# A change to a kernel

A Trainium2 kernel in raw Bass. Each change is traced through the code before it is run; then its result is given, and at the end why.

## The inputs

From the reference program:

~~~python
kernel_name = 'mk_prb_d1_jaxref_r4_476f96'
~~~

The reference program's inputs, by name, type and shape:

~~~text
L0_attn_u: float32 [1, 2048, 512]
L0_attn_in_proj_w: float32 [2320, 512]
L0_attn_conv_w: float32 [1280, 4]
L0_attn_conv_b: float32 [1280]
L0_attn_dt_bias: float32 [16]
L0_attn_A_log: float32 [16]
L0_attn_D_skip: float32 [16]
L0_attn_norm_w: float32 [1024]
L0_attn_out_proj_w: float32 [512, 1024]
L0_ffn_w_gate_router: float32 [8, 512]
L0_ffn_w_gate_proj: float32 [8, 192, 512]
L0_ffn_w_up_proj: float32 [8, 192, 512]
L0_ffn_w_down_proj: float32 [8, 512, 192]
~~~

## The kernel

This version passes the check below. Parts that the changes do not touch are left out, as marked.

~~~python
from contextlib import ExitStack
import concourse.bass as bass
from concourse import mybir
ALU = mybir.AluOpType
ACT = mybir.ActivationFunctionType
AX = mybir.AxisListType
F32 = mybir.dt.float32
F32R = mybir.dt.float32r
BF16 = mybir.dt.bfloat16
U32 = mybir.dt.uint32
I32 = mybir.dt.int32
SIZES = {F32: 4, F32R: 4, BF16: 2, U32: 4, I32: 4}
# ... lines 13 to 15 left out
INNER, STATE, HEADS, HD, TAPS = 1024, 128, 16, 64, 4
XB = INNER // P
CB = XB + 2
E, F = 8, 192
FH = F // 2
T = TOKENS // P
# ... lines 22 to 65 left out
def need(eng, semaphore, n):
    if n > 0:
        eng.wait_ge(semaphore, n)
# ... lines 69 to 76 left out
def block(nc, x, w_in, w_dtr, w_out, conv_w_in, conv_b_in, dt_bias, a_log, d_skip_in, norm_w_in, w_gu, w_down, ident_in,
          tri_in, row_in, part_in, sel_in, tab_in, out):
    with ExitStack() as ctx:
        def sem(name):
            return ctx.enter_context(nc.semaphore(name))
# ... lines 82 to 136 left out
        carry = sb("carry", [P, XB, 2, HD])
# ... lines 138 to 180 left out
        with ExitStack() as scan_banks:
# ... lines 182 to 184 left out
            pxb = [pb(f"pxb{i}", [P, 4, P]) for i in range(2)]
# ... lines 186 to 203 left out
        pad_out, tab_in_s = sem("pad_out"), sem("tab_in")
# ... lines 205 to 216 left out
        w_hi, w_lo, wo_done = sem("w_hi"), sem("w_lo"), sem("wo_done")
        in_full, inx_free, inz_free, tz_done = sem("in_full"), sem("inx_free"), sem("inz_free"), sem("tz_done")
        halo, tap, ctap, txd, xs_done = sem("halo"), sem("tap"), sem("ctap"), sem("txd"), sem("xs_done")
        bc_in = [sem(f"bc_in{i}") for i in range(2)]
        e2_in, res_in = sem("e2_in"), sem("res_in")
        btr, btok_done, xtr, xdt_done = sem("btr"), sem("btok_done"), sem("xtr"), sem("xdt_done")
        dsub, dec_done, seg, me = sem("dsub"), sem("dec_done"), sem("seg"), sem("me")
        e2_done, cbt, cbm_done, m_done, xdd_done = sem("e2_done"), sem("cbt"), sem("cbm_done"), sem("m_done"), sem("xdd_done")
        st, yoff, ydiag, ye, yd = sem("st"), sem("yoff"), sem("ydiag"), sem("ye"), sem("yd")
        cdec, cadd, yadd, ygate = sem("cdec"), sem("cadd"), sem("yadd"), sem("ygate")
        last_add, last_gate, ysqd, tree = sem("last_add"), sem("last_gate"), sem("ysqd"), sem("tree")
        op, ss, var_done, rstd_done = sem("op"), sem("ss"), sem("var_done"), sem("rstd_done")
        o_done, o_out = sem("o_done"), sem("o_out")
        route_sem, e1, b1, picks_done, pos_done, pos_read = (sem("route"), sem("e1"), sem("b1"), sem("picks_done"),
                                                             sem("pos_done"), sem("pos_read"))
        eidx_done, who_done, part_done, place_done, tok_done = sem("eidx_done"), sem("who_done"), sem("part_done"), sem("place_done"), sem("tok_done")
# ... lines 233 to 239 stand in the diff
        h_hi, h_lo, down, y_done = sem("h_hi"), sem("h_lo"), sem("down"), sem("y_done")
        y_out, may_add = [sem(f"y_out{i}") for i in range(2)], sem("may_add")
        x_g = x.rearrange("(q t p) d -> q p t d", p=P, t=2)
        xn_g = xn_d[0:TOKENS, :].rearrange("(q t p) d -> q p t d", p=P, t=2)
        x_t = x.rearrange("(t p) d -> t p d", p=P)
        out_t = out[0:TOKENS, :].rearrange("(t p) d -> t p d", p=P)
        cs_rows = cs_d.rearrange("(g t) h l -> g (t h) l", t=2)
        def x_of(q):
            return xfirst[q] if q < 2 else xin[q % 2]
        def columns(n):
            convolved, i = PAIRS[n]
            at = (2 * i + (0 if convolved else CB)) * P
            return slice(at, at + 2 * P)
        def slot_part(e, at, n, rows=P):
            return ew[0:rows, e, at:at + n]
        def gu_hi(e):
# ... lines 256 to 258 left out
        def d_hi(e):
            return slot_part(e, 2 * GU, DW, FH)
        def d_lo(e):
            return slot_part(e, 2 * GU + DW, DW, FH)
        def heads(vec, c):
            return vec[c][:, :].rearrange("p (a b) -> p b a", a=2).unsqueeze(3).broadcast_to([P, XB, 2, HD])
        def by_twos(eng, body, first):
            with eng.Fori((first - 1) // 2, (J - 3) // 2) as i:
                body(i * 2 + 1, 1, i)
                body(i * 2 + 2, 0, i + 1)
            for j in range(J - 2, J):
                body(j, j % 2, j // 2)
        def sync(sp):
            def load_x(q):
                need(sp, in_full, NP * (q - 1))
                sp.dma_start(x_of(q)[:, :, :], x_g[q]).then_inc(x_in[q % 2], 16)
            def load_w(n):
                sp.dma_start(w_as_read[:, n, 1, :, :], w_in[:, :, columns(n)]).then_inc(w_raw[n], 16)
            def store_xn(q):
                sp.wait_ge(xn_done, 2 * q + 2)
                sp.dma_start(xn_g[q], x_of(q)[:, :, :]).then_inc(xn_out[q % 2], 16)
            def store_rows(q):
                sp.wait_ge(rows_copied, q + 1)
                sp.dma_start(cs_rows[q], rows_sb).then_inc(cs_out, 16)
            def load_decays(t):
                sp.wait_ge(cs_out, 16 * (t // 2 + 1))
# ... lines 285 to 291 stand in the diff
                                 ).then_inc(e2_in, 16)
            def load_res(t):
                need(sp, o_done, t)
                sp.dma_start(res[:, :], x_t[t]).then_inc(res_in, 16)
            def store(t):
                sp.wait_ge(o_done, t + 1)
                sp.dma_start(out_t[t], o[:, :]).then_inc(o_out, 16)
            load_x(0)
            sp.dma_start(ident[:, :], ident_in).then_inc(ident_in_s, 16)
            load_x(1)
            sp.dma_start(wr_raw[:, :, :], w_dtr).then_inc(wr_in, 16)
            load_w(FIRST[0])
            load_w(FIRST[1])
            sp.dma_start(sel[:, :], sel_in).then_inc(sel_in_s, 16)
            sp.dma_start(bias_bc[:, :], dt_bias.broadcast_to([P, HEADS])).then_inc(dt_in, 16)
            sp.dma_start(a_bc[:, :], a_log.broadcast_to([P, HEADS])).then_inc(dt_in, 16)
# ... lines 308 to 311 left out
                           (norm_w[:, :], norm_w_in)):
                sp.dma_start(to, of).then_inc(c_in, 16)
            for n in range(4, NP):
                load_w(FIRST[n])
            store_xn(0)
            sp.dma_start(row[:, :], row_in.broadcast_to([P, ROW_N])).then_inc(row_in_s, 16)
            sp.dma_start(part[:, :], part_in).then_inc(row_in_s, 16)
            store_xn(1)
            store_rows(0)
            load_decays(0)
            sp.dma_start(wo[:, :, :], w_out).then_inc(wo_in, 16)
            load_decays(1)
            load_decays2(1)
            load_res(0)
            for t in range(T):
# ... lines 327 to 335 stand in the diff
                if c == 0 and g + 1 < G:
                    store_rows(g + 1)
                if t == T - 1:
                    sp.wait_ge(tok_done, 1)
                    load_expert(sp, 3)
                    load_expert(sp, 4)
# ... lines 342 to 348 stand in the diff
            load_expert(sp, 5)
            store(T - 1)
            sp.wait_ge(ss, T)
            load_expert(sp, 6)
            load_expert(sp, 7)
            sp.wait_ge(o_out, 16 * T)
            def may(j, par, r):
                if static(j, 1, 2):
                    sp.wait_ge(y_out[1 - par], 16)
                else:
                    sp.wait_ge(y_out[1 - par], sp.value_load(landed[0:1, bass.ds(j, 1)], min_val=16, max_val=8 * J + 16))
                sp.sem_inc(may_add, 1)
            sp.wait_ge(eidx_done, 3)
            for j in range(1, J):
                may(j, j % 2, j // 2)
        def load_expert(eng, e):
            eng.dma_start(gu_lo(e).bitcast(F32), w_gu[e].rearrange("p k n -> p (k n)")).then_inc(ew_in[e], 16)
            eng.dma_start(d_lo(e).bitcast(F32), w_down[e].rearrange("p k n -> p (k n)")).then_inc(ew_in[e], 16)
        def gpsimd(pool):
# ... lines 368 to 388 left out
            def factor(t):
                pool.wait_ge(var_done, t + 1)
                need(pool, o_done, t)
                pool.tensor_tensor(rstd[:, :], var[:, :], nhalf[:, 0:1], ALU.pow).then_inc(rstd_done, 1)
            for t in range(T):
                g, c = t // 2, t % 2
                if t < T - 1:
                    pool.wait_ge(xdt_done, 2 * t + 2)
                    pool.wait_ge(dec_done, t + 1)
                    need(pool, st, t)
                    pool.tensor_tensor(xdd[:, :, :, :], xdt[:, :, :, :], heads(dec, c), ALU.mult).then_inc(xdd_done, 1)
                if c == 0 and g + 2 < G:
                    root(g + 2)
                if 0 < t < T - 1:
                    sums(t - 1)
                if t == T - 1:
                    factor(t - 1)
                if t == T - 1:
                    break
                if t:
                    pool.wait_ge(yoff, 2 * t)
# ... lines 410 to 415 stand in the diff
                    pool.tensor_tensor(y[:, :, :], y[:, :, :], e2[:, :, :], ALU.add).then_inc(yadd, 1)
                    pool.wait_ge(yadd, t)
                pool.wait_ge(inz_free, NZ * (g + 1))
                pool.tensor_tensor(y[:, :, :], y[:, :, :], zs[g % 2][:, :, c * P:(c + 1) * P], ALU.mult).then_inc(ygate, 1)
            def gather(j):
                if j >= 2:
                    pool.wait_ge(gtr, j - 1 + CR)
                pool.indirect_dma_start(xg[j % 2][:, :], None, xn_d,
                                        bass.IndirectOffsetOnAxis(ap=idx[:, j:j + 1], axis=0)
                                        ).then_inc(xg_in[j % 2], 16)
            def add_rows(j):
                pool.wait_ge(y_done, j + 1 + CR)
                if j == 0:
                    pool.wait_ge(o_out, 16 * T)
                else:
                    pool.wait_ge(may_add, j)
                if j >= 2:
                    pool.wait_ge(y_out[j % 2], 16 * (j // 2))
                pool.indirect_dma_start(out, bass.IndirectOffsetOnAxis(ap=idx[:, j:j + 1], axis=0),
                                        yo[j % 2][:, :], None, compute_op=ALU.add).then_inc(y_out[j % 2], 16)
            pool.wait_ge(idx_done, 1)
            pool.wait_ge(pad_out, 64)
            pool.wait_ge(in_full, NP * G)
            for i in range(2):
                pool.wait_ge(xn_out[i], 16 * (G // 2))
            for j in range(4):
                gather(j)
            factor(T - 1)
            for j in range(1, J + 2):
                if j + 3 < J:
# ... lines 446 to 455 stand in the diff
            act.wait_ge(ew_in[e], 32)
            act.copy(gu_hi(e), gu_lo(e).bitcast(F32)).then_inc(gu_hi_done, 1)
        def down_high(act, e):
            act.copy(d_hi(e), d_lo(e).bitcast(F32)).then_inc(d_hi_done, 1)
        def gate_up_low(dve, e):
            dve.wait_ge(gu_hi_done, e + 1)
            dve.tensor_tensor(gu_lo(e), gu_lo(e).bitcast(F32), gu_hi(e).bitcast(F32), ALU.subtract
                              ).then_inc(gu_lo_done, 1)
        def down_low(dve, e):
            dve.wait_ge(d_hi_done, e + 1)
            dve.tensor_tensor(d_lo(e), d_lo(e).bitcast(F32), d_hi(e).bitcast(F32), ALU.subtract).then_inc(d_lo_done, 1)
        def turned_half(q, half):
            return (py if q == 1 else pxb)[half][:, :, :].rearrange("p (k a) l -> p k (a l)", k=2)
        def router_out(q):
            if q == 0:
                return po[0:2 * C, 0:GT], po[:, GT:GT + 2 * C]
            bank = pxb[0][:, :, :].rearrange("p b l -> p (b l)")
# ... lines 473 to 480 left out
        def scalar(act):
# ... lines 482 to 489 left out
            def router_rows(q):
                act.wait_ge(r_done, q + 1)
                need(act, j_done, q)
# ... lines 493 to 502 left out
            def stage(g, n):
# ... lines 504 to 507 left out
                if convolved:
                    if i == 0:
                        need(act, ctap, g * (3 * CB))
# ... lines 511 to 527 left out
            def decay_factors(t):
                c = t % 2
                act.wait_ge(dsub, t + 1)
                need(act, cdec, t - 2)
                act.activation(dec[c][:, :], dec[c][:, :], ACT.Exp)
                act.activation(cd[c][:, :], m[c][:, :, P - 1], ACT.Exp).then_inc(dec_done, 1)
                act.wait_ge(dec_done, t + 1)
            def kernel_part(t, part, parts):
                c = t % 2
                for hd in range(HEADS * part // parts, HEADS * (part + 1) // parts):
                    act.activation(m[c][:, hd, :], m[c][:, hd, :], ACT.Relu, bias=cs_tok[:, t % RING, hd:hd + 1],
                                   scale=-1.0).then_inc(seg, 1)
                if part == parts - 1:
                    act.wait_ge(seg, t * HEADS + HEADS)
                    act.activation(m[c][:, :, :], m[c][:, :, :], ACT.Exp, scale=-1.0).then_inc(me, 1)
            def square(t):
                need(act, ss, t)
                if t == 0:
# ... lines 546 to 557 stand in the diff
            group_high(0)
            weight_high(0)
            group_high(1)
            act.wait_ge(dt_in, 32)
            act.activation(a_bc[:, :], a_bc[:, :], ACT.Exp).then_inc(a_done, 1)
            weight_high(1)
            router_rows(0)
            weight_high(2)
            router_rows(1)
            weight_high(3)
            scores(0)
            scores(1)
            step_exp(0)
            weight_high(4)
            act.wait_ge(prep, 4)
            stage(0, 0)
# ... lines 574 to 593 left out
            for t in range(T):
                g, c = t // 2, t % 2
                taken = TAKEN[c] if g < G - 1 else ()
                more = t < T - 1
                prepares = g + 2 < G
                act.wait_ge(btr, t + 1)
                need(act, st, t)
                act.copy(btok[:, :], pk_b).then_inc(btok_done, 1)
                if t == T - 1:
                    gate_up_high(act, 1)
                    down_high(act, 1)
# ... lines 605 to 621 left out
                if more:
# ... lines 623 to 633 left out
                if more:
# ... lines 635 to 644 left out
                if more:
                    kernel_part(t + 1, 3, 4)
                if t == 0:
                    stage(1, 3)
                    act.wait_ge(st, 1)
                    for half in range(2):
                        act.copy(carry[:, 4 * half:4 * half + 4, :, :].rearrange("p b a d -> p (b a d)"),
                                 pxb[half][:, :, :].rearrange("p b l -> p (b l)")).then_inc(cadd, 1)
                if t == T - 2:
                    act.wait_ge(who_done, 1)
                    act.activation(who[:, :, 1, :], who[:, :, 2, :], ACT.Copy, scale=part[:, 0:1]).then_inc(part_done, 1)
                    gate_up_high(act, 0)
                    down_high(act, 0)
# ... lines 658 to 667 left out
                if static(j, 0):
                    act.wait_ge(prob_done, 1)
                if not static(j, 0, 1):
                    act.wait_ge(y_out[par], r * 16)
                act.activation(yo[par][:, :], pd[par][:, :], ACT.Copy,
                               scale=prob[:, bass.ds(j, 1)]).then_inc(y_done, 1)
            def body(j, par, r):
                act.wait_ge(gu, j + 1)
                act.wait_ge(hg_done, j + CR)
                act.activation(th[:, :], pg[par][:, 0:F], ACT.Tanh, scale=0.5).then_inc(th_done, 1)
                if not static(j, J - 2, J - 1):
                    high(j + 2, par)
                if not static(j, 0):
                    result(j - 1, 1 - par, r - 1 + par)
                act.wait_ge(htr, j + 1)
                act.copy(hh[par][:, :, :], ph[par]).then_inc(h_hi, 1)
# ... lines 684 to 699 stand in the diff
            norm = Chain(dve, ln_d)
            time = Chain(dve, soft)
            route = Chain(dve, route_sem)
            def statistics(q):
                dve.wait_ge(x_in[q % 2], 16 * (q // 2 + 1))
                need(dve, xn_done, 2 * (q - 1))
                for c in range(2):
                    dve.bn_stats(stats[q % 2][:, c, :], x_of(q)[:, c, :]).then_inc(bn_done, 1)
            def spread(q):
                st_q = stats[q % 2]
                dve.wait_ge(bn_done, 2 * q + 2)
                need(dve, rstdx_done, q)
                need(dve, xn_done, 2 * q)
                norm.step(dve.tensor_tensor(dif[:, :], st_q[:, :, 1], st_q[:, :, 4], ALU.subtract))
                norm.step(dve.scalar_tensor_tensor(out=veps[:, :], in0=st_q[:, :, 2], scalar=D * EPS, in1=st_q[:, :, 5],
                                                   op0=ALU.add, op1=ALU.add))
# ... lines 716 to 724 left out
            def normalise(q):
                dve.wait_ge(rstdx_done, q + 1)
                norm.after()
                for c in range(2):
                    xx = x_of(q)[:, c, :]
                    dve.tensor_scalar(xx, xx, mean[:, c:c + 1], rstdx[:, c:c + 1], ALU.subtract, ALU.mult
                                      ).then_inc(xn_done, 1)
            def group_low(q):
# ... lines 733 to 735 left out
                for half in range(2):
                    ks = slice(2 * half, 2 * half + 2)
                    dve.wait_ge(xh_done, 2 * q + half + 1)
                    dve.tensor_tensor(xl[q % 2][:, ks, :], turned_half(q, half), xh[q % 2][:, ks, :].bitcast(F32),
                                      ALU.subtract).then_inc(xl_done, 1)
            def weight_low(n):
                k = FIRST[n]
                dve.wait_ge(w_hi, n + 1)
                dve.tensor_tensor(whl[:, k, 1, :, :], w_as_read[:, k, 1, :, :], whl[:, k, 0, :, :].bitcast(F32),
                                  ALU.subtract).then_inc(w_lo, 1)
            def time_step(q, n):
# ... lines 747 to 780 left out
                else:
                    dve.wait_ge(a_done, 1)
                    dve.wait_ge(dt_done, passes(q))
                    need(dve, cum_done, q)
# ... lines 785 to 816 left out
            def decay_differences(t):
# ... lines 818 to 820 left out
                need(dve, xdd_done, t - 1)
                dve.tensor_tensor(dec[c][:, :], m[c][:, :, P - 1], cs_tok[:, t % RING, :], ALU.subtract).then_inc(dsub, 1)
# ... lines 823 to 851 left out
            def choose(part):
                if part == 0:
# ... lines 854 to 856 left out
                    route.step(dve.tensor_tensor(stri_b[:, :], tri[:, :], ident[:, :], ALU.subtract))
# ... lines 858 to 876 left out
                else:
# ... lines 878 to 885 left out
                    dve.tensor_tensor(m2[:, :], p2[:, :], m1[:, :], ALU.subtract).then_inc(b1, 1)
            def place_of(part):
                ppos = pxb[1][:, :, :].rearrange("p b l -> p (b l)")[:, 0:(T + 1) * E].rearrange("p (t e) -> p t e", e=E)
# ... lines 889 to 920 left out
            def probabilities():
# ... lines 922 to 929 left out
                for n in range(3):
                    route.after()
                    route.step(dve.tensor_copy(pieces[:, n, :], pp[:, :]))
                    if n < 2:
                        route.after()
                        route.step(dve.tensor_tensor(pp[:, :], pp[:, :], pieces[:, n, :], ALU.subtract))
            def table_one():
                dve.wait_ge(ctap, 3 * CB * G)
                dve.wait_ge(tab_in_s, 16)
# ... lines 939 to 953 left out
            def table():
                def given(n):
                    return pi[0][:, :, :].rearrange("p a l -> p (a l)")[:, n * J:(n + 1) * J]
                rows, pads = w1[:, :, :], w2[:, :, :]
                rows, pads = (a.rearrange("p t e -> p (t e)")[:, 0:J] for a in (rows, pads))
                route.step(dve.tensor_scalar(pads, tabc[:, TAB["pad"]], part[:, 0:1], None, ALU.add))
                dve.wait_ge(tok_done, 1)
                route.step(dve.tensor_scalar(rows, given(0), float(P), None, ALU.mult))
                route.step(dve.tensor_copy(prob[:, :], given(3)))
                route.after()
                route.step(dve.tensor_tensor(rows, rows, given(1), ALU.add))
                route.step(dve.scalar_tensor_tensor(out=pads, in0=given(2), scalar=-1.0, in1=pads, op0=ALU.add, op1=ALU.mult))
                route.step(dve.tensor_tensor(prob[:, :], prob[:, :], given(4), ALU.add))
                route.after()
                dve.tensor_tensor(idx[:, :], rows, pads, ALU.subtract).then_inc(idx_done, 1)
                dve.tensor_tensor(prob[:, :], prob[:, :], given(5), ALU.add).then_inc(prob_done, 1)
# ... lines 970 to 975 stand in the diff
                route.after()
                route.step(dve.tensor_reduce(ef[:, 0:J], ecmp[:, :, :], AX.X, ALU.add))
                route.after()
                route.step(dve.tensor_scalar(ef[:, 0:J], ef[:, 0:J], float(E - 1), None, ALU.min))
                route.after()
                dve.tensor_copy(eidx[:, :], ef[:, 0:J]).then_inc(eidx_done, 1)
                route.step(dve.scalar_tensor_tensor(out=pf[:, :], in0=by_step[:, 1, high], scalar=float(E),
                                                    in1=by_step[:, 0, high], op0=ALU.mult, op1=ALU.add))
                route.after()
                route.step(dve.scalar_tensor_tensor(out=pf[:, :], in0=pf[:, :], scalar=float(E),
                                                    in1=by_step[:, 1, low], op0=ALU.mult, op1=ALU.add))
                route.after()
                route.step(dve.scalar_tensor_tensor(out=pf[:, :], in0=pf[:, :], scalar=float(E),
                                                    in1=by_step[:, 0, low], op0=ALU.mult, op1=ALU.add))
                route.after()
# ... lines 991 to 997 stand in the diff
                route.after()
                dve.tensor_copy(landed[:, 1:J], ecmp[:, 1:J, 1]).then_inc(eidx_done, 1)
            statistics(0)
            spread(0)
            statistics(1)
            normalise(0)
            spread(1)
            dve.wait_ge(wr_hi, 1)
            dve.tensor_tensor(wrs[:, :, C:2 * C], wr_raw[:, :, :], wrs[:, :, 0:C].bitcast(F32), ALU.subtract
                              ).then_inc(wr_done, 1)
            normalise(1)
            group_low(0)
            weight_low(0)
            group_low(1)
            weight_low(1)
# ... lines 1013 to 1035 left out
            for t in range(T):
# ... lines 1037 to 1040 left out
                more = t < T - 1
                prepares = g + 2 < G
                def decayed(half):
                    blocks = slice(4 * half, 4 * half + 4)
                    dve.wait_ge(yoff, (t - 1) * 2 + half + 1)
                    dve.wait_ge(e2_done, t)
                    dve.tensor_tensor(e2[:, blocks, :], py[0][:, :, :], e2[:, blocks, :], ALU.mult).then_inc(ye, 1)
                def own(half):
                    dve.wait_ge(ydiag, t * 2 + half + 1)
                    if half == 0:
                        need(dve, op, t)
                        need(dve, ysqd, t)
                        if t == 0:
                            dve.wait_ge(xn_out[1], 16)
                    for b in range(4 * half, 4 * half + 4):
                        ins = dve.scalar_tensor_tensor(
# ... lines 1057 to 1071 stand in the diff
                    dve.wait_ge(xtr, t * 2 + half + 1)
                    dve.tensor_tensor(
                        xdt[:, 4 * half:4 * half + 4, :, :], pxb[half][:, :, :].rearrange("p b (a d) -> p b a d", a=2),
                        dt_tok[:, t % RING, :].rearrange("p (a b) -> p b a", a=2)[:, 4 * half:4 * half + 4, :]
                        .unsqueeze(3).broadcast_to([P, 4, 2, HD]), ALU.mult).then_inc(xdt_done, 1)
                dve.wait_ge(cbt, t + 1)
                dve.tensor_tensor(cbm[:, :], pk_cb, tri[:, :], ALU.mult).then_inc(cbm_done, 1)
                if t == 0:
                    stage(0, 8)
                elif c == 0:
                    if g + 1 < G:
                        cumulated(g + 1)
                    if prepares:
                        statistics(g + 2)
                        spread(g + 2)
                if t == T - 1:
                    for n in (0, 3, 4, 5):
                        table_given(n)
                    table_place(1)
                dve.wait_ge(me, t + 1)
                dve.wait_ge(cbm_done, t + 1)
                dve.tensor_tensor(m[c][:, :, :], m[c][:, :, :], cbm[:, :].unsqueeze(1).broadcast_to([P, HEADS, P]),
                                  ALU.mult).then_inc(m_done, 1)
                if more:
                    decay_differences(t + 1)
                if t == T - 3:
                    place_of(0)
# ... lines 1099 to 1104 stand in the diff
                    stage(1, 0)
                    statistics(2)
                    spread(2)
                    own(0)
                if c == 0 and prepares:
                    normalise(g + 2)
                if t == 0:
                    decay_rows(1)
                    stage(1, 1)
                if t == T - 4:
                    choose(0)
                for n in taken[:2] if t else ():
                    stage(g + 1, n)
                    if t == T - 4:
                        choose(n + 1)
                if t == T - 3:
                    probabilities()
                if t == T - 1:
                    decayed(0)
                    table()
# ... lines 1125 to 1131 stand in the diff
                if c == 0 and prepares:
                    group_low(g + 2)
                if t:
                    decayed(1)
                if 0 < t < T - 2:
                    variance(t - 1)
                if t:
# ... lines 1139 to 1145 stand in the diff
                    finish(t - 1)
                if c == 1 and prepares:
                    time_steps(g + 2, 10, 14)
# ... lines 1149 to 1163 stand in the diff
                    time_steps(g + 2, 14, 18)
            for done in (hg_done, x_lo):
                dve.sem_inc(done, CR)
            dve.sem_inc(h_lo, 2)
            dve.sem_inc(h_done, 2)
            def low(j, par):
                dve.wait_ge(x_hi, j + 1)
                dve.tensor_tensor(xgl[par][:, :, :], px[par][:, :, :], xgh[par][:, :, :].bitcast(F32),
                                  ALU.subtract).then_inc(x_lo, 1)
            def body(j, par, r):
                dve.wait_ge(th_done, j + 1)
                dve.scalar_tensor_tensor(out=hg[:, :], in0=th[:, :], scalar=1.0, in1=pg[par][:, 0:F],
                                         op0=ALU.add, op1=ALU.mult).then_inc(hg_done, 1)
                dve.wait_ge(hg_done, j + 1 + CR)
                if not static(j, 0):
                    dve.wait_ge(htr, j)
                dve.tensor_tensor(h[:, :], hg[:, :], pg[par][:, F:2 * F], ALU.mult).then_inc(h_done, 1)
                if not static(j, J - 2, J - 1):
                    low(j + 2, par)
                dve.wait_ge(h_hi, j + 1)
# ... lines 1184 to 1201 stand in the diff
                if convolved:
                    pe.wait_ge(inx_free, NX * g + i + 1)
                else:
                    pe.wait_ge(inz_free, NZ * g + i + 1)
            def turn_group(q):
                pe.wait_ge(xn_done, 2 * q + 2)
                if q >= 2:
                    pe.wait_ge(xdt_done, 2 * (2 * (q - 2)) + 2)
                for half in range(2):
                    for k in range(2):
                        for c in range(2):
                            kk = 2 * half + k
                            tr = pe.transpose(turned_half(q, half)[:, k, c * P:(c + 1) * P],
                                              x_of(q)[:, c, kk * P:(kk + 1) * P], ident[:, :])
                    tr.then_inc(turned, 1)
            def router(q):
# ... lines 1218 to 1262 left out
            def count_picks():
                ppos = pxb[1][:, :, :].rearrange("p b l -> p (b l)")[:, 0:(T + 1) * E].rearrange("p (t e) -> p t e", e=E)
                pe.wait_ge(picks_done, 1)
                pe.wait_ge(xdt_done, 2 * (T - 3) + 2)
                pe.matmul(ppos.rearrange("p t e -> p (t e)"), stri_b[:, :], picks[:, :, :].rearrange("p t e -> p (t e)"),
                          start=True, stop=False)
                for t in range(T):
                    mm = pe.matmul(ppos[:, t + 1:T + 1, :], ones_b[:, :], picks[:, t:t + 1, :].broadcast_to([P, T - t, E]),
                                   start=False, stop=t == T - 1)
                mm.then_inc(pos_done, 1)
            def tokens():
                pair_free(G - 1, NP - 1)
                pair_free(G - 1, NP - 2)
                pe.wait_ge(who_done, 5)
                pe.wait_ge(part_done, 1)
                given = pi[0][:, :, :].rearrange("p a l -> p (a l)")[:, 0:WHO * J]
                for n in range(2 * T):
                    if n % T == 0:
                        pe.wait_ge(place_done, n // T + 1)
                    mm = pe.matmul(given, place[:, n, :], who[:, n, :, :].rearrange("p c j -> p (c j)"),
# ... lines 1283 to 1296 stand in the diff
                if t < T - 2:
                    pe.wait_ge(tree, 3 * t + 3)
                    pe.matmul(pk_ss, ysq[:, 0, :], ones[:, :], start=True, stop=True).then_inc(ss, 1)
                    return
                pe.wait_ge(ysqd, t + 1)
                if t == T - 1:
                    pe.wait_ge(var_done, t)
                for b in range(XB):
                    mm = pe.matmul(pk_ss, ysq[:, b, :], ones[:, :], start=b == 0, stop=b == XB - 1)
                mm.then_inc(ss, 1)
            pe.wait_ge(ident_in_s, 16)
            turn_group(0)
            turn_group(1)
            router(0)
            router(1)
            join(0)
# ... lines 1313 to 1322 left out
            for t in range(T):
# ... lines 1324 to 1331 left out
                def off(half):
                    need(pe, ye, (t - 1) * 2 + half)
                    for b in range(4):
                        cols = carry[:, 4 * half + b, :, :].rearrange("p a d -> p (a d)")
                        mm = pe.matmul(py[0][:, b, :], cols, xs[par][:, XB + 1, tok], start=True, stop=True)
                    mm.then_inc(yoff, 1)
                def diag(half):
                    need(pe, yd, t * 2 + half)
# ... lines 1340 to 1345 left out
                need(pe, var_done, t - 1)
                need(pe, cbm_done, t)
# ... lines 1348 to 1352 left out
                need(pe, cadd, t * 2)
                for half in range(2):
                    for b in range(4):
                        tr = pe.transpose(pxb[half][:, b, :], xs[par][:, 4 * half + b, tok], ident[:, :])
# ... lines 1357 to 1421 left out
                for half in range(2):
                    mm = pe.matmul(pxb[half][:, :, :].rearrange("p b l -> p (b l)"), btok[:, :],
                                   xdd[:, 4 * half:4 * half + 4, :, :].rearrange("p b a d -> p (b a d)"),
                                   start=True, stop=True)
                mm.then_inc(st, 1)
# ... lines 1427 to 1441 left out
                at, n, rows = ww
                return ew[0:rows, bass.ds(e, 1), at + k * n:at + (k + 1) * n].rearrange("p e n -> p (e n)")
            def gate_up(j, par, e):
                pe.wait_ge(x_lo, j + 1 + CR)
                pe.wait_ge(h_done, j + 1)
                if static(j, *range(E)):
                    pe.wait_ge(gu_lo_done, j + 1)
                n = 0
                for xx, ww in ((xgh, guh), (xgh, gul), (xgl, guh)):
                    for k in range(KD):
                        mm = pe.matmul(pg[par][:, 0:2 * F], xx[par][:, k, :], of(ww, e, k), start=n == 0, stop=n == 11)
                        n += 1
                mm.then_inc(gu, 1)
            def down_product(j, par, e):
                pe.wait_ge(h_lo, j + 3)
# ... lines 1457 to 1466 stand in the diff
                        mm = pe.matmul(pd[par][:, :], xx[par][:, k, :], of(ww, e, k), start=n == 0, stop=n == 5)
                        n += 1
                mm.then_inc(down, 1)
            def turn_hidden(j, par):
                pe.wait_ge(h_done, j + 3)
                pe.wait_ge(h_lo, j + 1)
                if static(j, 0):
                    pe.wait_ge(var_done, T)
                for k in range(2):
                    tr = pe.transpose(ph[par][:, k, :], h[:, k * FH:(k + 1) * FH], ident[:, :])
                tr.then_inc(htr, 1)
            def expert_of(j):
                return pe.value_load(eidx[0:1, bass.ds(j, 1)], min_val=0, max_val=E - 1)
            def body(j, par, r):
                if static(j, 0):
# ... lines 1482 to 1506 left out
            for j in range(9):
                body(j, j % 2, j // 2)
            by_twos(pe, body, 9)
# ... lines 1510 to 1566 left out
~~~

## The check

Each version is built for the chip and then run in the instruction-level simulator with its race detector on. The run must end, and the outputs must be finite and agree with the reference within bounds. A version can fail by a data race, a semaphore race, a deadlock, NaN or inf, wrong values, a read of memory that it has not written, or a refusal by the build. The simulator fills memory that was never written with NaN and refuses most reads of bytes that still belong to an earlier tile. The race detector takes semaphore waits and drains, with what follows from them, as order. Queue order serves between TensorE's matmuls and transposes, except in the row-tile case below; on another engine it does not order a compute instruction's write after an earlier compute instruction's read, whatever the distance. It also counts as data races, when nothing orders them, two engines on one PSUM bank and 32-partition quadrant, reads included; two matmuls from different row tiles of one tiling mode into one bank and quadrant; and two Pool instructions in which different Q7 cores both read or both write the same 16 partitions, the cores being counted from each operand's start partition. A wait on an engine's compute instruction covers its earlier compute instructions. Most reads of SBUF or PSUM bytes last written under another tensor's name are refused, padding included.

## Change 1, to the kernel above

~~~diff
--- before.py
+++ after.py
@@ -233,7 +233,6 @@
         prob_done, idx_done = sem("prob_done"), sem("idx_done")
         ew_in = [sem(f"ew_in{e}") for e in range(E)]
         gu_hi_done, d_hi_done, gu_lo_done, d_lo_done = sem("gu_hi"), sem("d_hi"), sem("gu_lo"), sem("d_lo")
-        d_lo_pool = sem("d_lo_pool")
         xg_in = [sem(f"xg_in{i}") for i in range(2)]
         gtr, x_hi, x_lo, gu = sem("gtr"), sem("x_hi"), sem("x_lo"), sem("gu")
         th_done, hg_done, h_done, htr = sem("th_done"), sem("hg_done"), sem("h_done"), sem("htr")
@@ -285,7 +284,10 @@
                 need(sp, ydiag, 2 * (t - 1))
                 sp.dma_start(m[t % 2][:, :, :], cs_d[t].unsqueeze(0).broadcast_to([P, HEADS, P])).then_inc(bc_in[t % 2], 16)
             def load_decays2(t):
-                need(sp, yadd, t - 1)
+                if t < T - 1:
+                    need(sp, yadd, t - 1)
+                else:
+                    sp.wait_ge(last_add, 2)
                 for half in range(2):
                     sp.dma_start(e2[half * HD:(half + 1) * HD, :, :],
                                  cs_d[t][half * XB:(half + 1) * XB, :].unsqueeze(0).broadcast_to([HD, XB, P])
@@ -327,9 +329,11 @@
                 g, c = t // 2, t % 2
                 if c == 0 and g + 2 < G:
                     load_x(g + 2)
+                if t > 1 and c == 0:
+                    load_decays2(t)
                 if 0 < t < T - 1:
                     load_decays(t + 1)
-                if t > 1:
+                if t > 1 and c == 1:
                     load_decays2(t)
                 if c == 0 and g + 2 < G:
                     store_xn(g + 2)
@@ -342,7 +346,7 @@
                 if t:
                     store(t - 1)
                     load_res(t)
-                if t == T - 3:
+                if t == T - 4:
                     sp.wait_ge(in_full, NP * (G - 1))
                     sp.dma_start(tabc[:, :], tab_in.broadcast_to([P, TAB_N])).then_inc(tab_in_s, 16)
             sp.wait_ge(ydiag, 2 * T)
@@ -410,6 +414,8 @@
                     pool.wait_ge(cadd, 2 * t)
                     pool.tensor_tensor(carry[:, :, :, :], carry[:, :, :, :], heads(cd, c), ALU.mult).then_inc(cdec, 1)
                     factor(t - 1)
+                if t == T - 2:
+                    continue
                 pool.wait_ge(yd, 2 * t + 2)
                 if t:
                     pool.wait_ge(ye, 2 * t)
@@ -446,10 +452,6 @@
                     gather(j + 3)
                 if j >= 2:
                     add_rows(j - 2)
-                if 2 <= j < E:
-                    pool.wait_ge(d_hi_done, j + 1)
-                    pool.tensor_tensor(d_lo(j), d_lo(j).bitcast(F32), d_hi(j).bitcast(F32), ALU.subtract
-                                       ).then_inc(d_lo_pool, 1)
             for i in range(2):
                 pool.wait_ge(y_out[i], 16 * ((J + 1 - i) // 2))
         def gate_up_high(act, e):
@@ -546,12 +548,15 @@
                     act.wait_ge(xn_out[0], 16)
                 if t == T - 1:
                     for half in range(2):
-                        act.wait_ge(last_gate, half + 1)
+                        act.wait_ge(last_gate, half + 3)
                         ins = act.activation(ysq[:, 4 * half:4 * half + 4, :], y[:, 4 * half:4 * half + 4, :],
                                              ACT.Square)
                     ins.then_inc(ysqd, 1)
                     return
-                act.wait_ge(ygate, t + 1)
+                if t < T - 2:
+                    act.wait_ge(ygate, t + 1)
+                else:
+                    act.wait_ge(last_gate, 2)
                 act.activation(ysq[:, :, :], y[:, :, :], ACT.Square).then_inc(ysqd, 1)
             act.wait_ge(wr_in, 16)
             act.copy(wrs[:, :, 0:C], wr_raw[:, :, :]).then_inc(wr_hi, 1)
@@ -684,16 +689,16 @@
             gate_up_high(act, 2)
             down_high(act, 2)
             square(T - 1)
+            gate_up_high(act, 3)
+            down_high(act, 3)
             high(0, 0)
             high(1, 1)
-            gate_up_high(act, 3)
-            down_high(act, 3)
             for j in range(7):
                 body(j, j % 2, j // 2)
-                if j in (0, 1, 3, 4):
-                    gate_up_high(act, (4, 5, 5, 6, 7)[j])
-                if j in (0, 2, 4, 5):
-                    down_high(act, (4, 4, 5, 5, 6, 7)[j])
+                if j in (1, 4, 5, 6):
+                    down_high(act, j + 1 if j > 4 else 3 + (j + 2) // 3)
+                if j in (0, 2, 3, 4):
+                    gate_up_high(act, j + 3 if j else 4)
             by_twos(act, body, 7)
             result(J - 1, (J - 1) % 2, (J - 1) // 2)
         def vector(dve):
@@ -970,6 +975,7 @@
             def experts_of_tiles():
                 by_step = ef[:, :].rearrange("o (i two) -> o two i", two=2)
                 low, high = slice(0, (J - 3) // 2), slice(1, (J - 1) // 2)
+                dve.wait_ge(tab_in_s, 16)
                 route.after()
                 route.step(dve.tensor_tensor(ecmp[:, :, :], tabc[0:1, TAB["tile"]].unsqueeze(2).broadcast_to([1, J, E]),
                                              end[0:1, :].unsqueeze(1).broadcast_to([1, J, E]), ALU.is_ge))
@@ -991,7 +997,6 @@
                 dve.tensor_copy(packed[:, :], pf[:, :]).then_inc(eidx_done, 1)
                 route.step(dve.tensor_tensor(ecmp[:, 1:J, 0], ef[:, 1:J], ef[:, 0:J - 1], ALU.is_gt))
                 route.after()
-                dve.wait_ge(tab_in_s, 16)
                 dve.wait_ge(ctap, 3 * CB * G)
                 route.step(dve.scalar_tensor_tensor(out=ecmp[:, 1:J, 1], in0=ecmp[:, 1:J, 0], scalar=16.0,
                                                     in1=tabc[0:1, TAB["lag"]][:, 1:J], op0=ALU.mult, op1=ALU.add))
@@ -1057,15 +1062,23 @@
                             out=y[:, b, :], in0=xs[par][:, b, tok], scalar=d_skip[:, b:b + 1],
                             in1=py[1][:, b - 4 * half, :], op0=ALU.mult, op1=ALU.add)
                     ins.then_inc(yd, 1)
-                    if t == T - 1:
+                    if t >= T - 2:
                         blocks = slice(4 * half, 4 * half + 4)
+                        done = 2 * (t - T + 2) + half + 1
                         dve.wait_ge(yd, t * 2 + half + 1)
                         dve.wait_ge(ye, (t - 1) * 2 + half + 1)
                         dve.tensor_tensor(y[:, blocks, :], y[:, blocks, :], e2[:, blocks, :], ALU.add
                                           ).then_inc(last_add, 1)
-                        dve.wait_ge(last_add, half + 1)
+                        dve.wait_ge(last_add, done)
                         dve.tensor_tensor(y[:, blocks, :], y[:, blocks, :], zs[par][:, blocks, tok], ALU.mult
                                           ).then_inc(last_gate, 1)
+                def carried():
+                    dve.wait_ge(cdec, t)
+                    dve.wait_ge(st, t + 1)
+                    for half in range(2):
+                        sl = carry[:, 4 * half:4 * half + 4, :, :].rearrange("p b a d -> p (b a d)")
+                        dve.tensor_tensor(sl, pxb[half][:, :, :].rearrange("p b l -> p (b l)"), sl,
+                                          ALU.add).then_inc(cadd, 1)
                 need(dve, ydiag, t * 2)
                 dve.wait_ge(dt_done, passes(g))
                 for half in range(2):
@@ -1099,6 +1112,7 @@
                     place_of(1)
                 elif t == T - 2:
                     table_one()
+                    decayed(0)
                     table_place(0)
                 if t == 0:
                     cumulated(1)
@@ -1125,7 +1139,7 @@
                     variance(t - 1)
                 if c == 0 and 0 < g < G - 1:
                     decay_rows(g + 1)
-                if more and t:
+                if 0 < t < T - 2:
                     decayed(0)
                 if c == 1 and prepares:
                     time_steps(g + 2, 0, 10)
@@ -1139,7 +1153,7 @@
                     own(0)
                 if t == T - 2:
                     variance(t - 1)
-                    experts_of_tiles()
+                    carried()
                 for n in taken[2:3]:
                     stage(g + 1, n)
                 if t:
@@ -1149,15 +1163,12 @@
                 own(1)
                 if t == T - 1:
                     break
-                if t:
-                    dve.wait_ge(cdec, t)
-                    dve.wait_ge(st, t + 1)
-                for half in range(2) if t else ():
-                    sl = carry[:, 4 * half:4 * half + 4, :, :].rearrange("p b a d -> p (b a d)")
-                    dve.tensor_tensor(sl, pxb[half][:, :, :].rearrange("p b l -> p (b l)"), sl,
-                                      ALU.add).then_inc(cadd, 1)
+                if 0 < t < T - 2:
+                    carried()
                 for n in taken[3:4]:
                     stage(g + 1, n)
+                if t == T - 3:
+                    experts_of_tiles()
                 for n in taken[4:]:
                     stage(g + 1, n)
                 if c == 1 and prepares:
@@ -1184,18 +1195,21 @@
                 dve.tensor_tensor(hl[par][:, :, :], ph[par], hh[par][:, :, :].bitcast(F32),
                                   ALU.subtract).then_inc(h_lo, 1)
             gate_up_low(dve, 0)
+            gate_up_low(dve, 1)
             down_low(dve, 0)
             low(0, 0)
             low(1, 1)
-            gate_up_low(dve, 1)
+            gate_up_low(dve, 2)
             variance(T - 1)
             down_low(dve, 1)
             finish(T - 1)
-            for j in range(7):
+            for j in range(9):
                 body(j, j % 2, j // 2)
-                if j + 2 < E:
-                    gate_up_low(dve, j + 2)
-            by_twos(dve, body, 7)
+                if j in (0, 2, 3, 5, 6, 7):
+                    down_low(dve, (2, 0, 3, 4, 0, 5, 6, 7)[j])
+                if j in (0, 1, 3, 4, 5):
+                    gate_up_low(dve, (3, 4, 0, 5, 6, 7)[j])
+            by_twos(dve, body, 9)
         def tensor(pe):
             def pair_free(g, n):
                 convolved, i = pair(g, n)
@@ -1283,14 +1297,14 @@
                                    start=n == 0, stop=n == 2 * T - 1)
                 mm.then_inc(tok_done, 1)
             def project(t):
-                if t < T - 1:
+                if t < T - 2:
                     pe.wait_ge(ygate, t + 1)
                 need(pe, o_done, t)
                 if t == 0:
                     pe.wait_ge(wo_done, XB)
                 for b in range(XB):
-                    if t == T - 1 and b % 4 == 0:
-                        pe.wait_ge(last_gate, b // 4 + 1)
+                    if t >= T - 2 and b % 4 == 0:
+                        pe.wait_ge(last_gate, 2 * (t - T + 2) + b // 4 + 1)
                     mm = pe.matmul(po[:, :], y[:, b, :], wo[:, b, :], start=b == 0, stop=b == XB - 1)
                 mm.then_inc(op, 1)
             def squares(t):
@@ -1457,10 +1471,7 @@
                 if not static(j, 0):
                     pe.wait_ge(y_done, j - 1 + CR)
                 if static(j, *range(E)):
-                    if j < 2:
-                        pe.wait_ge(d_lo_done, j + 1)
-                    else:
-                        pe.wait_ge(d_lo_pool, j - 1)
+                    pe.wait_ge(d_lo_done, j + 1)
                 n = 0
                 for xx, ww in ((hh, dh), (hh, dl), (hl, dh)):
                     for k in range(2):
~~~

### Trace

**1. Hunks in order.**
- `d_lo_pool` goes.
- `load_decays2(T-1)` waits `last_add` 2 instead of `yadd`.
- SP issues `load_decays2` ahead of `load_decays` on even t.
- The `tabc` load moves from T-3 to T-4.
- Pool skips its y add and gate at T-2.
- Pool loses the `d_lo(2..7)` subtractions.
- ACT `square` waits on `last_gate` at T-2 and T-1 with new counts.
- The ACT order of `gate_up_high`/`down_high` changes.
- `experts_of_tiles` gets its `tab_in_s` wait first and moves from T-2 to the end of T-3.
- `own` adds and gates on DVE for T-2 too.
- The carry addition becomes `carried`, and at T-2 it precedes `own(1)`.
- `decayed(0)` moves up at T-2.
- The DVE expert prologue unrolls nine bodies and takes all low parts.
- PE `project` and `down_product` wait on the new counts.

**2. Counts of the y semaphores.** Do all waiters still reach their number? Pool now gives `yadd` for t = 1..T-3 and `ygate` for t = 0..T-3, so `yadd` ends at T-3 and `ygate` at T-2. `load_decays2(T-2)` asks `yadd` T-3, which is met; T-1 goes to `last_add`. `project(T-3)` and `square(T-3)` ask `ygate` T-2, which is met. `done = 2 * (t - T + 2) + half + 1` gives 1, 2 at T-2 and 3, 4 at T-1. ACT asks 2, then 3 and 4; PE asks 1, 2, then 3, 4. One engine increments each of these in order, so no other increment meets a wait.

**3. Does y at T-2 race?** `own(0)` needs `op` t and `ysqd` t, that is, project and square of T-3. PE reached that project through `ygate` T-2, so Pool's last write of y precedes it. At T-1 `own(0)` needs `op` T-1 and `ysqd` T-1, which cover both readers of T-2's y. Inside `own`, `yd` is waited before the add and `last_add` before the multiply, so DVE reads after its own writes are ordered.

**4. e2.** At T-2 the add waits `ye` (T-3)*2+half+1, the product made by `decayed(half)`. The next DMA into e2 waits `last_add` 2, both adds. Here nothing remains open.

**5. zs read by DVE without `inz_free`.** Pool used to wait `inz_free` for this group. The writer of zs is in a left-out part. If DVE writes it in `stage`, the last of group G-1 falls at T-3, and the wait on `yd` covers earlier DVE work. The printed `own` already read the same `zs[par]` at T-1 with no direct wait; this alone does not prove T-2, because the old Pool wait reached DVE through `ygate` and `op`. PE's waits on `inz_free` show it marks the last reader of the projection, which fits a DVE product. No fault is visible.

**6. Can `carried` before `own(1)` hang at T-2?** It waits `cdec` T-2 and `st` T-1. Pool's `cdec` needs `yoff` 2(T-2) and `cadd` 2(T-2). `off(1)` needs `ye` 2(T-3)+1, given by `decayed(0)`, which is now earlier. `diag(1)` needs `yd` 2(T-2)+1, given by `own(0)`, ahead of `carried`. `st` needs xdd from Pool, issued at the head of its turn. None of these printed waits asks for `own(1)` of T-2. Pool then does `factor(T-3)`, whose `var_done` T-2 is given by `variance(T-3)` just before `carried`. `finish(T-3)` follows.

**7. `decayed(0)` early at T-2.** It waits `e2_done` T-2 and `yoff` 2(T-3)+1. The DMA for e2 waits `yadd` T-3 of the previous turn. Of DVE work formerly ahead of it only `table_place(0)` now lies after it; `place_done` is asked in `tokens`, not in `off`. With SP's new order, T-2 loads e2 before `load_decays(T-1)`: its wait needs `own(1)` of T-3, which does not need m of T-1.

**8. `experts_of_tiles` at T-3.** Its inputs: `end` comes from `place_of(0)`, `place_of(1)` earlier in T-3, then `route.after()`. `tabc` is waited at the top; SP issues that load at T-4 after `in_full` NP*(G-1), and SP's earlier stores there ask only `o_done` T-4.

Is the wait `ctap` 3*CB*G a hang, with `taken[4:]` still behind it on DVE? At t=0, `xdt` needs `xtr` and `cbm` needs `cbt` before `stage(0, 8)`; both need all convolved blocks. So pair 8 is not convolved. NP is 9, since CB+XB = 18 blocks make nine pairs, and the slices of TAKEN leave at most the tail after four. A tail of pair 8 adds nothing to `ctap`. The contents of TAKEN are left out, so only this inference is available.

**9. Memory of `tabc`, `ecmp`, `ef`.** The tabc DMA keeps its real guard, `in_full`; the turn was no guard. Where `ecmp` lies is left out. Its first write now precedes the `ctap` wait, where `table_one` used to have made it. No printed line shows an alias with convolution scratch.

**10. Expert order on ACT.** Before the loop: gates 0..3 and downs 0..3. In the loop, gates: j=0→4, 2→5, 3→6, 4→7. Downs: j=1→3+3//3=4, 4→3+6//3=5, 5→6, 6→7. Both run in order, so `gu_hi_done` and `d_hi_done` count experts truly. `gate_up_high(3)` ahead of `high(0, 0)` waits `ew_in[3]`, which SP loads after `tok_done`; that needs no x_hi.

**11. Expert order on DVE.** Gates: 0, 1, 2 before; then j=0→3, 1→4, 3→5, 4→6, 5→7. Downs: 0, 1 before; then j=0→2, 2→3, 3→4, 5→5, 6→6, 7→7. The zeros in the tuples are never selected.

Needs on ACT: gate 4 after DVE body 1 needs ACT after body 0; gate 5 after body 3 needs ACT body 2; gate 6 after 4 needs 3; gate 7 after 5 needs 4. Down 4 after 3 needs 1; down 5 after 5 needs 4; down 6 after 6 needs 5; down 7 after 7 needs 6. ACT is asked for a body no later than the DVE body just done, and DVE body j already waited `h_hi` j+1.

Does PE want them sooner? Gate e formerly came after body e-2; 5, 6, 7 stay there, 3 and 4 come a body earlier. `down_product(j)` waits `h_lo` j+3, body j's own increment with the two given in advance, and down j follows body j immediately at latest. ACT's `result(j)` comes in body j+1. No cycle forms.

**12. Data of `d_lo`.** DVE waits `d_hi_done` e+1; ACT waited `ew_in[e]` 32 before its copies, so the DMA precedes the in-place subtraction. PE waits `d_lo_done` j+1 for j below 8. The VectorE operands both start at partition 0, so the quadrant hazard the Trainium skill's VectorE page describes does not arise. `by_twos(dve, body, 9)` starts at 9 after nine static bodies, parity odd first.

**13. Weighing.** No printed line yields a cycle, a race or a wrong count. The riskiest new access is DVE's T-2 use of y and e2, closed by `sp.wait_ge(last_add, 2)` and the `last_gate` counts. What remains is the unseen placement of `ecmp` and the list TAKEN. The forecast is a pass.

Verdict before the run: it passes the check (chance of passing: 75 in 100).

### Result

The version passed the check. It also gave the right result on a Trainium2 chip.

## Why change 1 passed

A near version failed with a data race:

~~~text
RaceCondition: Single-core race (core 0)
READ(tabc_156) without proper synchronization with prior op WRITE(tabc_156) that updates tab_in to 16, but this READ only waited on tab_in >= 0. The prior op is SDMA packets on HWDGE queue of SP (qSPDynamicHW) engines 0,1,2,3,4,5,6,7,8,9,10,11,12,13,14,15 (#114 on engine 0).
Prior Instruction I-380 :  SP DMACopy wait:S[in_full]>=63 out=[dt.float32@tabc_156_set:[[277, 128], [1, 277]]] in=[dt.float32@in_tab_in_set:[[0, 128], [1, 277]]] queue=qSPDynamicHW mode=Copy oob_is_err=True cce_op=AluOpType.bypass single_packet=False ant_dge_precooked=True  update:S[tab_in]+=16
[cut]
~~~

From that version to this one:

~~~diff
--- before.py
+++ after.py
@@ -347,5 +347,5 @@
                     store(t - 1)
                     load_res(t)
-                if t == T - 3:
+                if t == T - 4:
                     sp.wait_ge(in_full, NP * (G - 1))
                     sp.dma_start(tabc[:, :], tab_in.broadcast_to([P, TAB_N])).then_inc(tab_in_s, 16)
@@ -976,4 +976,5 @@
                 by_step = ef[:, :].rearrange("o (i two) -> o two i", two=2)
                 low, high = slice(0, (J - 3) // 2), slice(1, (J - 1) // 2)
+                dve.wait_ge(tab_in_s, 16)
                 route.after()
                 route.step(dve.tensor_tensor(ecmp[:, :, :], tabc[0:1, TAB["tile"]].unsqueeze(2).broadcast_to([1, J, E]),
@@ -997,5 +998,4 @@
                 route.step(dve.tensor_tensor(ecmp[:, 1:J, 0], ef[:, 1:J], ef[:, 0:J - 1], ALU.is_gt))
                 route.after()
-                dve.wait_ge(tab_in_s, 16)
                 dve.wait_ge(ctap, 3 * CB * G)
                 route.step(dve.scalar_tensor_tensor(out=ecmp[:, 1:J, 1], in0=ecmp[:, 1:J, 0], scalar=16.0,
~~~

Moving `experts_of_tiles()` from T-2 to T-3 is where this could most easily break. Its first comparison reads `tabc[0:1, TAB["tile"]]`. In the passing kernel `table_one()` ran earlier on DVE at T-2, and its `dve.wait_ge(tab_in_s, 16)` covered that read. At T-3 `table_one()` has not run yet. The added `dve.wait_ge(tab_in_s, 16)` at the head of `experts_of_tiles()` now covers it.

In the near version that wait stood only before the `TAB["lag"]` read. Its message reports a read of `tabc_156` that "only waited on tab_in >= 0" against the SP copy I-380, which raises `tab_in` to 16. The cut message does not name the reader; in that version the `TAB["tile"]` comparison is the only printed read of `tabc` with no `tab_in_s` wait ahead of it. The rule comes from the check: semaphore waits and drains make order. The DMA page agrees that only the full completion count shows the data has landed.

Starting the load at T-4 adds no order of its own and likely shortens the new wait. Waiting there on a T-3 load closes no printed cycle, since that turn's `store(t - 1)` needs `finish(t - 1)`, which DVE reaches before `experts_of_tiles()` (not run).

The trace in hindsight. The forecast was right. Step 8 decided it: "`tabc` is waited at the top". Step 9 rightly notes that the turn was no guard.

Step 8 is false in "SP's earlier stores there ask only `o_done` T-4". `store_rows(g + 1)` also stands ahead at that even turn and asks `rows_copied` G, since g is G-2; the load's old turn already had it ahead.

Step 13 ranked y and e2 as riskiest; the near run failed at `tabc`. The recounts in steps 2, 10 and 11 hold.

Step 5 (who writes zs), step 8 (TAKEN's tail) and step 9 (where `ecmp` lies) rested on left-out lines. The pass settles these doubts for the simulator; the chip run gave the right result.

To carry over. When a routine moves ahead of another on the same engine, list the waits that the other made for it, and check that each DMA-loaded table is waited for before the routine's first read of it, not only before a later one.
